# A change to a kernel

A Trainium2 kernel in Tile for eight cores. Each change is traced through the code before it is run; then its result is given, and at the end why.

## The inputs

From the reference program:

~~~python
kernel_name = 'mk_conv_seq_d1_conv_nchw256_40551f'
~~~

The reference program's inputs, by name, type and shape, before any split over the cores:

~~~text
x: bfloat16 [16, 256, 96, 96]
L0_conv_prototypes: bfloat16 [1, 16, 256]
L0_conv_pos_embed: bfloat16 [1, 256, 64, 64]
L0_conv_q_w: bfloat16 [256, 256]
L0_conv_q_b: bfloat16 [256]
L0_conv_k_w: bfloat16 [256, 256]
L0_conv_k_b: bfloat16 [256]
L0_conv_v_w: bfloat16 [256, 256]
L0_conv_v_b: bfloat16 [256]
L0_conv_out_w: bfloat16 [256, 256]
L0_conv_out_b: bfloat16 [256]
L0_conv_dw_w: bfloat16 [256, 1, 3, 3]
L0_conv_bn_g: bfloat16 [256]
L0_conv_bn_b: bfloat16 [256]
L0_conv_bn_mean: bfloat16 [256]
L0_conv_bn_var: bfloat16 [256]
L0_conv_gn_g: bfloat16 [256]
L0_conv_gn_b: bfloat16 [256]
~~~

## The kernel

This version passes the check below. Lines that stand in the diff are not repeated here, as marked.

~~~python
import numpy as np
import ml_dtypes
import concourse.bass as bass
from concourse import mybir
from concourse.expressions_rust import smax, smin
from concourse.libnrt import PhysicalAddress
from concourse.replica_groups import get_dma_mask_from_physical, logical_to_physical_core_id
BF = mybir.dt.bfloat16
F32 = mybir.dt.float32
ACT = mybir.ActivationFunctionType
ALU = mybir.AluOpType
AX = mybir.AxisListType
ET = mybir.EngineType
# ... lines 14 to 24 stand in the diff
    return {}
def _consts():
    ident = np.eye(128, dtype=np.float32)
    s0 = np.zeros((128, 98), np.float32)
    s1 = np.zeros((128, 98), np.float32)
    for w in range(96):
        s0[w, w + 1] = 1
        s1[w, w] = 1
    u6 = np.zeros((128, 96), np.float32)
    for w in range(96):
        k, r = divmod(w, 3)
        for j, v in {0: ((2 * k - 1, 1), (2 * k, 5)), 1: ((2 * k, 3), (2 * k + 1, 3)),
                     2: ((2 * k + 1, 5), (2 * k + 2, 1))}[r]:
            u6[min(max(j, 0), 63), w] += v
    e = np.zeros((128, 2, 256), np.float32)
    mo = np.zeros((128, 2), np.float32)
    for j in range(2):
        for r in range(4):
            dy = r - j
            for p in range(P):
                if 0 <= dy <= 2:
                    e[dy * 3 + 0, j, r * 16 + p] = 1
                    e[dy * 3 + 1, j, 64 + r * 16 + p] = 1
                    e[dy * 3 + 2, j, 128 + r * 16 + p] = 1
                if dy == 1:
                    mo[64 + r * 16 + p, j] = 1
    cb = np.concatenate([ident, s0, s1, u6, e.reshape(128, 512)], axis=1).astype(ml_dtypes.bfloat16)
    blk = np.kron(np.eye(4, dtype=np.float32), np.ones((32, 32), np.float32)) / (32.0 * HW)
    cf = np.concatenate([blk, mo], axis=1).astype(np.float32)
    m = np.ones((8, 14), np.float32)
    m[0, 0] = 0
    m[7, 13] = 0
    return cb, cf, m
def kernel(tc, ins, outs):
    nc = tc.nc
    out = outs[0]
    x = ins["x"]
    I = {k[len("L0_conv_"):]: v for k, v in ins.items() if k.startswith("L0_conv_")}
    cbn, cfn, mn = _consts()
    cb_d = nc.inline_tensor(cbn, name="cst_b")
    cf_d = nc.inline_tensor(cfn, name="cst_f")
    m_d = nc.inline_tensor(mn, name="cst_m")
    from contextlib import ExitStack
    with ExitStack() as es:
        sb = es.enter_context(tc.sbuf_pool(name="sb", bufs=1))
        wk = es.enter_context(tc.sbuf_pool(name="wk", bufs=2))
        pcv = es.enter_context(tc.psum_pool(name="pcv", bufs=2))
# ... lines 72 to 79 stand in the diff
        plm = sb.tile([96, SR * 16], BF, name="plm")
        PLB = sb.tile([96, 8, SR * 16], BF, name="PLB")
        cb = sb.tile([128, cbn.shape[1]], BF, name="cb")
# ... lines 83 to 142 stand in the diff
            t = wk.tile([128, n], F32, name="rt" + tag)
            nc.vector.tensor_scalar(out=y[:].bitcast(I32), in0=v.bitcast(I32), scalar1=1, scalar2=None, op0=ALU.arith_shift_right)
            nc.vector.tensor_scalar(out=y[:].bitcast(I32), in0=y[:].bitcast(I32), scalar1=-1.0, scalar2=float(0x5F3759DF), op0=ALU.mult, op1=ALU.add)
            for _ in range(3):
                nc.vector.tensor_tensor(out=t[:], in0=y[:], in1=y[:], op=ALU.mult)
                nc.vector.scalar_tensor_tensor(out=t[:], in0=t[:], scalar=-0.5, in1=v, op0=ALU.mult, op1=ALU.mult)
                nc.vector.scalar_tensor_tensor(out=y[:], in0=t[:], scalar=1.5, in1=y[:], op0=ALU.add, op1=ALU.mult)
            return y
        ones = sb.tile([1, 128], BF, name="ones")
        nc.vector.memset(ones[:], 1.0)
        kb_bc = sb.tile([128, 2, 16], BF, name="kb_bc")
        vb_bc = sb.tile([128, 2, 128], BF, name="vb_bc")
        for h in range(2):
            nc.vector.tensor_copy(out=kb_bc[:, h, :], in_=vc[:, 0, h:h + 1].broadcast_to([128, 16]))
            nc.vector.tensor_copy(out=vb_bc[:, h, :], in_=vc[:, 1, h:h + 1].broadcast_to([128, 128]))
        protT = sb.tile([128, 2, 16], BF, name="protT")
        for h in range(2):
# ... lines 160 to 166 stand in the diff
                nc.tensor.matmul(t[:], lhsT=kw[:, d, h * 128:(h + 1) * 128], rhs=qw[:, d, :], start=d == 0, stop=d == 1)
            nc.vector.tensor_copy(out=Msb[:, h, :], in_=t[:])
        AT = sb.tile([128, 2, 16], BF, name="AT")
        a0 = sb.tile([1, 16], BF, name="a0")
        for h in range(3):
            n, cs = (128, slice(h * 128, (h + 1) * 128)) if h < 2 else (1, slice(C, C + 1))
            t = pm.tile([128, 16], F32, name="pm")
            for d in range(2):
                nc.tensor.matmul(t[0:n, :], lhsT=Msb[:, d, cs], rhs=protT[:, d, :], start=d == 0, stop=False)
            for d in range(2):
                nc.tensor.matmul(t[0:n, :], lhsT=qw[:, d, cs], rhs=kb_bc[:, d, :], start=False, stop=d == 1)
            nc.vector.tensor_scalar(out=AT[:, h, :] if h < 2 else a0[:], in0=t[0:n, :], scalar1=SCALE, scalar2=None, op0=ALU.mult)
        t = pm.tile([64, 10, 16], F32, name="pm")
        for i in range(10):
            for h in range(2):
                nc.tensor.matmul(t[:, i, :], lhsT=posA[:, h, i, :], rhs=AT[:, h, :], start=h == 0, stop=False)
            nc.tensor.matmul(t[:, i, :], lhsT=ones[:, 0:64], rhs=a0[:], start=False, stop=True)
        GA = sb.tile([64, 160], BF, name="GA")
        nc.vector.tensor_copy(out=GA[:], in_=t[:].rearrange("p i q -> p (i q)"))
        t = pm.tile([96, 160], F32, name="pm")
        nc.tensor.matmul(t[:], lhsT=U6, rhs=GA[:], start=True, stop=True)
        t6 = sb.tile([96, 5, 2, 16], F32, name="t6")
        nc.vector.tensor_scalar(out=t6[:].rearrange("p a b q -> p (a b q)"), in0=t[:], scalar1=1.0 / 36, scalar2=None, op0=ALU.mult)
        t3 = sb.tile([96, 4, 16], F32, name="t3")
        nc.vector.tensor_scalar(out=t3[:], in0=t6[:, 1:5, 0, :], scalar1=3.0, scalar2=None, op0=ALU.mult)
        PLA = sb.tile([96, 15, 16], F32, name="PLA")
        plv = PLA[:].rearrange("p (k r) q -> p k r q", r=3)
        nc.vector.scalar_tensor_tensor(out=plv[:, :, 0, :], in0=t6[:, :, 0, :], scalar=5.0, in1=t6[:, :, 1, :], op0=ALU.mult, op1=ALU.add)
# ... lines 195 to 201 stand in the diff
                nc.tensor.transpose(t[:, c, :], ow[:, c, d * 128:(d + 1) * 128], ident)
            nc.scalar.copy(out=owT[:, d, :], in_=t[:].rearrange("p c q -> p (c q)"))
        M2 = sb.tile([128, 2, C], BF, name="M2")
        for h in range(2):
            t = pm.tile([128, C], F32, name="pm")
            for d in range(2):
                nc.tensor.matmul(t[:], lhsT=vw[:, d, h * 128:(h + 1) * 128], rhs=owT[:, d, :], start=d == 0, stop=d == 1)
            nc.scalar.copy(out=M2[:, h, :], in_=t[:])
        t = pm.tile([128, C], F32, name="pm")
        protR = sb.tile([128, 2, 8, 16], BF, name="protR")
        for h in range(2):
            nc.vector.tensor_copy(out=protR[:, h], in_=protT[:, h:h + 1, :].broadcast_to([128, 8, 16]))
        for d in range(2):
            nc.tensor.matmul(t[:], lhsT=protR[:, d].rearrange("p a q -> p (a q)"), rhs=M2[:, d, :], start=d == 0, stop=False)
        for d in range(2):
            nc.tensor.matmul(t[:], lhsT=vb_bc[:, d, :], rhs=owT[:, d, :], start=False, stop=False)
        nc.tensor.matmul(t[:], lhsT=ones[:], rhs=obr[:], start=False, stop=True)
        VR = sb.tile([128, C], F32, name="VR")
        nc.vector.tensor_copy(out=VR[:], in_=t[:])
        vf = sb.tile([128, len(names), 2], F32, name="vf")
        nc.vector.tensor_copy(out=vf[:], in_=vc[:])
        inv = sb.tile([128, 2], F32, name="inv")
        beta = sb.tile([128, 2], F32, name="beta")
        nc.vector.tensor_scalar(out=inv[:], in0=vf[:, 5, :], scalar1=EPS, scalar2=None, op0=ALU.add)
        nc.vector.tensor_tensor(out=inv[:], in0=rsqrt(inv[:], 2, "2")[:], in1=vf[:, 2, :], op=ALU.mult)
        nc.vector.tensor_tensor(out=beta[:], in0=inv[:], in1=vf[:, 4, :], op=ALU.mult)
        nc.vector.tensor_tensor(out=beta[:], in0=vf[:, 3, :], in1=beta[:], op=ALU.subtract)
        dws = sb.tile([128, 2, 9], BF, name="dws")
        dwT = sb.tile([9, C], BF, name="dwT")
        for h in range(2):
            nc.vector.tensor_scalar(out=dws[:, h, :], in0=dwr[:, h, :], scalar1=inv[:, h:h + 1], scalar2=None, op0=ALU.mult)
            t = pm.tile([9, 128], BF, name="pm")
            nc.tensor.transpose(t[:], dws[:, h, :], ident)
            nc.vector.tensor_copy(out=dwT[:, h * 128:(h + 1) * 128], in_=t[:])
        W1, W2, WO = [], [], []
        for j in range(2):
            w1 = sb.tile([128, C], BF, name=f"w1_{j}")
            w2_ = sb.tile([128, C], BF, name=f"w2_{j}")
            wo = sb.tile([128, C], BF, name=f"wo_{j}")
            t = pm.tile([128, 2, C], F32, name="pm")
            nc.tensor.matmul(t[:, 0, :], lhsT=E[j][:, 0:128], rhs=dwT[:], start=True, stop=True)
            nc.tensor.matmul(t[:, 1, :], lhsT=E[j][:, 128:256], rhs=dwT[:], start=True, stop=True)
            nc.vector.tensor_tensor(out=w1[:], in0=t[:, 0, :], in1=VR[:], op=ALU.mult)
            nc.vector.tensor_tensor(out=w2_[:], in0=t[:, 1, :], in1=VR[:], op=ALU.mult)
            nc.scalar.activation(out=wo[:], in_=VR[:], func=ACT.Copy, scale=mo[j])
            W1.append(w1)
            W2.append(w2_)
            WO.append(wo)
        def softmax(xt, rows, pl, attn_out, mask=None):
            n = len(rows)
            lg = pm.tile([96, n, 16], F32, name="pm")
            for r in range(n):
                for h in range(2):
                    nc.tensor.matmul(lg[:, r, :], lhsT=rows[r][h], rhs=AT[:, h, :], start=h == 0, stop=h == 1)
            L = wk.tile([96, 24, 16], F32, name="L")
            s = wk.tile([96, 24], F32, name="s")
            nc.vector.tensor_tensor(out=L[:, 0:n], in0=lg[:], in1=pl, op=ALU.add)
            nc.vector.tensor_reduce(out=s[:, 0:n], in_=L[:, 0:n], axis=AX.X, op=ALU.max)
            nc.vector.tensor_tensor(out=L[:, 0:n], in0=L[:, 0:n], in1=s[:, 0:n].unsqueeze(2).broadcast_to([96, n, 16]), op=ALU.subtract)
            nc.scalar.activation(out=L[:, 0:n], in_=L[:, 0:n], func=ACT.Exp)
            r_ = wk.tile([96, 24], F32, name="rr")
            nc.vector.tensor_reduce(out=r_[:, 0:n], in_=L[:, 0:n], axis=AX.X, op=ALU.add)
            nc.vector.reciprocal(out=r_[:, 0:n], in_=r_[:, 0:n])
            if mask is not None:
                nc.vector.tensor_tensor(out=r_[:, 0:n], in0=r_[:, 0:n], in1=mask, op=ALU.mult)
            nc.vector.tensor_tensor(out=attn_out, in0=L[:, 0:n], in1=r_[:, 0:n].unsqueeze(2).broadcast_to([96, n, 16]), op=ALU.mult)
        def im2col(attn, im, g0, ng):
            t = pm.tile([128, ng, 98], F32, name="pm")
            for g in range(ng):
                a = attn[:, 2 * (g0 + g):2 * (g0 + g) + 4, :].rearrange("p r q -> p (r q)")
                nc.tensor.matmul(t[0:64, g, :], lhsT=a, rhs=S0, start=True, stop=True)
                nc.tensor.matmul(t[64:128, g, :], lhsT=a, rhs=S1, start=True, stop=True)
            nc.scalar.copy(out=im[:, g0:g0 + ng, :], in_=t[:])
        def conv(im, h, xv, g0, ng, sums, si):
            hs = slice(h * 128, (h + 1) * 128)
            n = ng * W
            cv = pcv.tile([128, 2, 512], F32, name="cv")
            yps = []
            for j in range(2):
                yp = py.tile([128, 512], F32, name="yp")
                yps.append(yp)
                i0 = im[:, g0:g0 + ng, 0:96]
                nc.tensor.matmul(cv[:, j, 0:n], lhsT=W1[j][:, hs], rhs=i0, start=True, stop=False)
                nc.tensor.matmul(yp[:, 0:n], lhsT=ident, rhs=xv[:, g0:g0 + ng, j, :], start=True, stop=False)
                nc.tensor.matmul(cv[:, j, 0:n], lhsT=W2[j][:, hs], rhs=im[:, g0:g0 + ng, 2:98], start=False, stop=True)
                nc.tensor.matmul(yp[:, 0:n], lhsT=WO[j][:, hs], rhs=i0, start=False, stop=True)
            g = wk.tile([128, 2, 384], BF, name="g")
            nc.scalar.activation(out=g[:, :, 0:n], in_=cv[:, :, 0:n], func=ACT.Gelu, bias=beta[:, h:h + 1])
            for j in range(2):
                nc.vector.scalar_tensor_tensor(
                    out=xv[:, g0:g0 + ng, j, :], in0=yps[j][:, 0:n].rearrange("p (g w) -> p g w", w=W), scalar=1.0,
                    in1=g[:, j, 0:n].rearrange("p (g w) -> p g w", w=W), op0=ALU.mult, op1=ALU.add,
                    accum_out=sums[:, si + j:si + j + 1])
        def affine(mean, msq, hs, n, pool_pow):
            sc = wk.tile([128, 4, 2], F32, name="sc")
# ... lines 297 to 342 stand in the diff
                t = pm.tile([128, 4], F32, name="pm")
                nc.tensor.matmul(t[:], lhsT=blk, rhs=tot[:], start=True, stop=True)
                tv = t[:].rearrange("p (h k) -> p h k", k=2)
                sc = affine(tv[:, :, 0], tv[:, :, 1], slice(0, 2), 2, True)
# ... lines 347 to 442 stand in the diff
~~~

## The check

Each version is built for the chip and then run in the instruction-level simulator with its race detector on. The run must end, and the outputs must be finite and agree with the reference within bounds. A version can fail by a data race, a semaphore race, a deadlock, NaN or inf, wrong values, a read of memory that it has not written, or a refusal by the build. The simulator fills memory that was never written with NaN and refuses most reads of bytes that still belong to an earlier tile. Tile gives a tile its slot at its first write; tiles of one tag take their slots in the order in which the code first writes them, while other ready work may be reordered; a deadlock over slots is found when the kernel is built. The race detector takes semaphore waits and drains, with what follows from them, as order. Queue order serves between TensorE's matmuls and transposes, except in the row-tile case below; on another engine it does not order a compute instruction's write after an earlier compute instruction's read, whatever the distance. It also counts as data races, when nothing orders them, two engines on one PSUM bank and 32-partition quadrant, reads included; two matmuls from different row tiles of one tiling mode into one bank and quadrant; and two Pool instructions in which different Q7 cores both read or both write the same 16 partitions, the cores being counted from each operand's start partition. A wait on an engine's compute instruction covers its earlier compute instructions. Most reads of SBUF or PSUM bytes last written under another tensor's name are refused, padding included.

## Change 1, to the kernel above

~~~diff
--- before.py
+++ after.py
@@ -14,11 +14,13 @@
 NCORES = 8
 B, C, H, W, P = 16, 256, 96, 96, 16
 HW = H * W
-NA = 2
+AB = [1, 2, 3, 4, 5, 6, 7, 8, 0]
+NA = len(AB)
 SR = H // NCORES
 SP_ = SR * W
-NS = 8
+NSL = 4
 UQ = HW // 2
+DEPTH = 3
 EPS = 1e-5
 SCALE = C ** -0.5
 def input_shard_spec():
@@ -72,8 +74,8 @@
         py = es.enter_context(tc.psum_pool(name="py", bufs=2))
         pm = es.enter_context(tc.psum_pool(name="pm", bufs=2))
         pid = nc.sync.partition_id()
-        slots = [sb.tile([128, UQ], BF, name=f"slot{k}") for k in range(NS)]
-        xB = [sb.tile([128, 2, HW], BF, name=f"xB{j}") for j in range(2)]
+        slots = [sb.tile([128, HW], BF, name=f"slot{k}") for k in range(NSL)]
+        xB = sb.tile([128, 2, HW], BF, name="xB")
         xA = [sb.tile([128, 2, 14, W], BF, name=f"xA{b}") for b in range(NA)]
         stx = [sb.tile([128, 4], F32, name=f"stx{b}") for b in range(NA)]
         rst = [sb.tile([128, 8, 4], F32, name=f"rst{b}") for b in range(NA)]
@@ -83,60 +85,71 @@
         cf = sb.tile([128, cfn.shape[1]], F32, name="cf")
         mA = sb.tile([96, 14], F32, name="mA")
         prot = sb.tile([16, C], BF, name="prot")
-        kw = sb.tile([128, 2, C], BF, name="kw")
-        qw = sb.tile([128, 2, C + 1], BF, name="qw")
-        vw = sb.tile([128, 2, C], BF, name="vw")
-        ow = sb.tile([128, 2, C], BF, name="ow")
+        imB = sb.tile([128, 48, 98], BF, name="imB")
+        scratch, off = imB[:].rearrange("p a b -> p (a b)"), [0]
+        def carve(*shape):
+            n = int(np.prod(shape))
+            v = scratch[:, off[0]:off[0] + n]
+            off[0] += n + n % 2
+            if len(shape) == 2:
+                return v.rearrange("p (a b) -> p a b", b=shape[1])
+            return v.rearrange("p (a b c) -> p a b c", b=shape[1], c=shape[2])
+        kw, qw, vw, ow = carve(2, C), carve(2, C + 1), carve(2, C), carve(2, C)
+        posA = carve(2, 10, 64)
+        Msb, owT = carve(2, C + 1), carve(2, C)
         dwr = sb.tile([128, 2, 9], BF, name="dwr")
         obr = sb.tile([1, C], BF, name="obr")
-        posA = sb.tile([128, 2, 10, 64], BF, name="posA")
         names = ["k_b", "v_b", "bn_g", "bn_b", "bn_mean", "bn_var", "gn_g", "gn_b"]
         vc = sb.tile([128, len(names), 2], BF, name="vc")
         ident, S0, S1, U6 = cb[:, 0:128], cb[0:96, 128:226], cb[0:96, 226:324], cb[0:64, 324:420]
         E = [cb[0:9, 420 + 256 * j:676 + 256 * j] for j in range(2)]
         blk, mo = cf[:, 0:128], [cf[:, 128 + j:129 + j] for j in range(2)]
         xr = x.rearrange("b (h p) r w -> b p h r w", p=128)
+        xrow = x.rearrange("b c r w -> (b c r) w")
         posr = I["pos_embed"].rearrange("o (h p) i j -> (o p) h i j", p=128)
         w2 = lambda n: I[n].rearrange("(h p) e -> p h e", p=128)
         v2 = lambda n: I[n].rearrange("(h p) -> p h", p=128)
+        def load_strip(b):
+            if AB[b]:
+                src = xrow[bass.ds(pid * SR + (AB[b] * C * H - 1), C * H), :].rearrange("(h p r) w -> p h r w", p=128, r=H)
+                nc.sync.dma_start(out=xA[b][:], in_=src[:, :, 0:14, :])
+            else:
+                top = smax(pid * SR - 1, 0)
+                bot = smin(pid * SR + SR, H - 1)
+                nc.sync.dma_start(out=xA[b][:, :, 1:13, :], in_=xr[0][:, :, bass.ds(pid * SR, SR), :])
+                nc.sync.dma_start(out=xA[b][:, :, 0:1, :], in_=xr[0][:, :, bass.ds(top, 1), :])
+                nc.sync.dma_start(out=xA[b][:, :, 13:14, :], in_=xr[0][:, :, bass.ds(bot, 1), :])
+        nc.sync.dma_start(out=kw, in_=w2("k_w"))
         nc.sync.dma_start(out=prot[:], in_=I["prototypes"][0])
-        nc.sync.dma_start(out=kw[:], in_=w2("k_w"))
-        nc.sync.dma_start(out=qw[:, :, 0:C], in_=w2("q_w"))
+        nc.scalar.dma_start(out=qw[:, :, 0:C], in_=w2("q_w"))
         nc.scalar.dma_start(out=cb[:], in_=cb_d[:, :])
         with nc.allow_non_contiguous_dma("vectors"):
-            nc.gpsimd.dma_start(out=qw[:, :, C], in_=v2("q_b"))
-            for i, n in enumerate(names):
-                nc.gpsimd.dma_start(out=vc[:, i, :], in_=v2(n))
-            nc.gpsimd.dma_start(out=obr[:], in_=I["out_b"].rearrange("(o c) -> o c", o=1))
-            nc.scalar.dma_start(out=dwr[:], in_=I["dw_w"].rearrange("(h p) o a b -> p h (o a b)", p=128))
-        def load_strip(b):
-            top = smax(pid * SR - 1, 0)
-            bot = smin(pid * SR + SR, H - 1)
-            nc.sync.dma_start(out=xA[b][:, :, 1:13, :], in_=xr[b][:, :, bass.ds(pid * SR, SR), :])
-            nc.sync.dma_start(out=xA[b][:, :, 0:1, :], in_=xr[b][:, :, bass.ds(top, 1), :])
-            nc.sync.dma_start(out=xA[b][:, :, 13:14, :], in_=xr[b][:, :, bass.ds(bot, 1), :])
+            nc.scalar.dma_start(out=qw[:, :, C], in_=v2("q_b"))
+            nc.scalar.dma_start(out=vc[:, 0, :], in_=v2("k_b"))
         load_strip(0)
         nc.sync.dma_start(out=posA[:, :, 1:9, :], in_=posr[:, :, bass.ds(pid * 8, 8), :])
         nc.sync.dma_start(out=posA[:, :, 0:1, :], in_=posr[:, :, bass.ds(smax(pid * 8 - 1, 0), 1), :])
         nc.sync.dma_start(out=posA[:, :, 9:10, :], in_=posr[:, :, bass.ds(smin(pid * 8 + 8, 63), 1), :])
-        nc.scalar.dma_start(out=vw[:], in_=w2("v_w"))
-        nc.scalar.dma_start(out=ow[:], in_=w2("out_w"))
+        nc.sync.dma_start(out=mA[:], in_=m_d[bass.ds(pid, 1), :].broadcast_to([96, 14]))
+        nc.scalar.dma_start(out=vw, in_=w2("v_w"))
+        nc.scalar.dma_start(out=ow, in_=w2("out_w"))
+        with nc.allow_non_contiguous_dma("vectors"):
+            nc.scalar.dma_start(out=dwr[:], in_=I["dw_w"].rearrange("(h p) o a b -> p h (o a b)", p=128))
+            for i, n in enumerate(names):
+                if i:
+                    nc.scalar.dma_start(out=vc[:, i, :], in_=v2(n))
+            nc.scalar.dma_start(out=obr[:], in_=I["out_b"].rearrange("(o c) -> o c", o=1))
         nc.scalar.dma_start(out=cf[:], in_=cf_d[:, :])
-        nc.sync.dma_start(out=mA[:], in_=m_d[bass.ds(pid, 1), :].broadcast_to([96, 14]))
-        load_strip(1)
-        zc = sb.tile([128, 1], F32, name="zc")
+        for b in range(1, NA):
+            load_strip(b)
         mhalf = sb.tile([128, 2], F32, name="mhalf")
         nc.vector.memset(mhalf[:], -0.5)
-        nc.vector.memset(zc[:], 0.0)
-        nc.gpsimd.memset(xB[1][:, 0, :].bitcast(F32), 0.0)
-        nc.scalar.copy(out=xB[1][:, 1, :].bitcast(F32), in_=zc[:].broadcast_to([128, HW // 2]))
-        for j in range(2):
-            bid = pid + NA if j == 0 else smin(pid + (NA + 7), B - 1)
-            bsrc = xr.rearrange("b p h r w -> b p h (r w)")[bass.ds(bid, 1)]
-            kw_ = {} if j == 0 else dict(cond=pid > 0)
-            for q in range(4):
-                cs = slice(q * 24 * W, (q + 1) * 24 * W)
-                nc.sync.dma_start(out=xB[j][:, :, cs], in_=bsrc[:, :, :, cs].rearrange("o p h f -> (o p) h f"), **kw_)
+        for h in range(2):
+            nc.gpsimd.memset(xB[:, h, :].bitcast(F32), 0.0)
+        bsrc = xr.rearrange("b p h r w -> b p h (r w)")[bass.ds(pid + (NA - 1), 1)]
+        for q in range(4):
+            cs = slice(q * 24 * W, (q + 1) * 24 * W)
+            nc.sync.dma_start(out=xB[:, :, cs], in_=bsrc[:, :, :, cs].rearrange("o p h f -> (o p) h f"), cond=pid > 0)
         def rsqrt(v, n, tag):
             I32 = mybir.dt.int32
             y = wk.tile([128, n], F32, name="ry" + tag)
@@ -160,7 +173,6 @@
             t = pm.tile([128, 16], BF, name="pm")
             nc.tensor.transpose(t[:], prot[:, h * 128:(h + 1) * 128], ident[0:16, 0:16])
             nc.vector.tensor_copy(out=protT[:, h, :], in_=t[:])
-        Msb = sb.tile([128, 2, C + 1], BF, name="Msb")
         for h in range(2):
             t = pm.tile([128, C + 1], F32, name="pm")
             for d in range(2):
@@ -195,7 +207,6 @@
         nc.vector.scalar_tensor_tensor(out=plv[:, :, 1, :], in0=t6[:, :, 1, :], scalar=5.0, in1=t6[:, :, 0, :], op0=ALU.mult, op1=ALU.add)
         nc.vector.scalar_tensor_tensor(out=plv[:, 0:4, 2, :], in0=t6[:, 0:4, 1, :], scalar=3.0, in1=t3[:], op0=ALU.mult, op1=ALU.add)
         nc.vector.tensor_copy(out=plm[:], in_=PLA[:, 1:13, :].rearrange("p r q -> p (r q)"))
-        owT = sb.tile([128, 2, C], BF, name="owT")
         for d in range(2):
             t = pm.tile([128, 2, 128], BF, name="pm")
             for c in range(2):
@@ -297,46 +308,56 @@
             m, v, a, b_ = (sc[:, k, 0:n] for k in range(4))
             nc.vector.tensor_copy(out=m, in_=mean)
             nc.vector.tensor_tensor(out=v, in0=m, in1=m, op=ALU.mult)
-            nc.vector.tensor_tensor(out=v, in0=msq, in1=v, op=ALU.subtract)
-            nc.vector.tensor_scalar(out=v, in0=v, scalar1=0.0, scalar2=EPS, op0=ALU.max, op1=ALU.add)
+            nc.vector.scalar_tensor_tensor(out=v, in0=msq, scalar=EPS, in1=v, op0=ALU.add, op1=ALU.subtract)
             if pool_pow:
+                nc.gpsimd.tensor_scalar(out=v, in0=v, scalar1=EPS, scalar2=None, op0=ALU.max)
                 nc.gpsimd.tensor_tensor(out=a, in0=v, in1=mhalf[:, 0:n], op=ALU.pow)
                 r = a
             else:
+                nc.vector.tensor_scalar(out=v, in0=v, scalar1=EPS, scalar2=None, op0=ALU.max)
                 r = rsqrt(v, n, str(n))[:]
             nc.vector.tensor_tensor(out=a, in0=r, in1=vf[:, 6, hs], op=ALU.mult)
             nc.vector.tensor_tensor(out=b_, in0=m, in1=a, op=ALU.mult)
             nc.vector.tensor_tensor(out=b_, in0=vf[:, 7, hs], in1=b_, op=ALU.subtract)
             return sc
-        junk = sb.tile([128, 24 * W], BF, name="junk")
+        junk = sb.tile([128, SP_], BF, name="junk")
         yA = [xA[b][:, :, 1:13, :].rearrange("p h r w -> p h (r w)") for b in range(NA)]
-        nsem = 1 + NA + 2 * NS + 7 * 2 * NA
+        NU = 2 * NA
+        NSUB = 2 * NSL
         grp = [list(range(8))]
+        nsem = 1 + NA + 4 + NSL + NU + 2 * NSUB
         with tc.collective(replica_groups=grp, shared_outs=[PLB[:], *(r[:] for r in rst), *(s[:] for s in slots)], sems=nsem) as cc:
-            s_pl = cc.sems[0]
-            s_st = cc.sems[1:1 + NA]
-            s_slot = cc.sems[1 + NA:1 + NA + NS]
-            s_credit = cc.sems[1 + NA + NS:1 + NA + 2 * NS]
-            s_a = cc.sems[1 + NA + 2 * NS:]
+            it = iter(cc.sems)
+            take = lambda n: [next(it) for _ in range(n)]
+            s_pl, = take(1)
+            s_st, s_first, s_land, s_open = take(NA), take(4), take(NSL), take(NU)
+            s_sub, s_credit = take(NSUB), take(NSUB)
             inc = cc.remote_dma_broadcast_einops(PLB[:], plm[:], remote_sem=s_pl, repeat="R p f -> S p R f")
             cc.wait_inc(s_pl, inc, acquire=[PLB[:]])
-            attnA, imA, sumA = [], [], []
-            for b in range(NA):
-                at = sb.tile([96, 14, 16], BF, name=f"attnA{b}")
+            outr = out.rearrange("b (h p) r w -> b h p (r w)", p=128)
+            def route(arm, to):
+                src = arm.pa.phys
+                dst = logical_to_physical_core_id(arm.logical - arm.logical % 8 + to)
+                pa = PhysicalAddress.from_phys(dst, node_id=arm.node_id_4)
+                return dict(pid=pa.pnc, routing_id=pa.rid), get_dma_mask_from_physical(src % 128, dst)
+            def mask_from(arm, frm):
+                src = logical_to_physical_core_id(arm.logical - arm.logical % 8 + frm)
+                return get_dma_mask_from_physical(src, arm.pa.phys % 128)
+            def attend(b):
+                at = wk.tile([96, 14, 16], BF, name="attnA", bufs=3)
                 softmax(xA[b], [[xA[b][:, h, r, :] for h in range(2)] for r in range(14)], PLA[:, 0:14, :], at[:], mask=mA[:])
-                attnA.append(at)
-            for b in range(NA):
-                im = sb.tile([128, 6, 98], BF, name=f"imA{b}")
-                im2col(attnA[b], im, 0, 3)
-                im2col(attnA[b], im, 3, 3)
-                sums = sb.tile([128, 8], F32, name=f"sumA{b}")
-                for h in range(2):
-                    xv = xA[b][:, h, 1:13, :].rearrange("p (g j) w -> p g j w", j=2)
-                    for q in range(2):
-                        conv(im, h, xv, 3 * q, 3, sums, h * 4 + q * 2)
-                    nc.scalar.activation(out=junk[:, 0:SP_], in_=xA[b][:, h, 1:13, :].rearrange("p r w -> p (r w)"), func=ACT.Square,
-                                         accum_out=stx[b][:, 2 * h + 1:2 * h + 2])
-                    nc.vector.tensor_reduce(out=stx[b][:, 2 * h:2 * h + 1], in_=sums[:, 4 * h:4 * h + 4], axis=AX.X, op=ALU.add)
+                return at
+            def columns(at):
+                im = wk.tile([128, 6, 98], BF, name="imA")
+                im2col(at, im, 0, 3)
+                im2col(at, im, 3, 3)
+                return im
+            def strip_half(b, im, h, sums):
+                xv = xA[b][:, h, 1:13, :].rearrange("p (g j) w -> p g j w", j=2)
+                for q in range(2):
+                    conv(im, h, xv, 3 * q, 3, sums, h * 4 + q * 2)
+                nc.scalar.activation(out=junk[:], in_=yA[b][:, h, :], func=ACT.Square, accum_out=stx[b][:, 2 * h + 1:2 * h + 2])
+                nc.vector.tensor_reduce(out=stx[b][:, 2 * h:2 * h + 1], in_=sums[:, 4 * h:4 * h + 4], axis=AX.X, op=ALU.add)
             def finish_strip(b):
                 tot = wk.tile([128, 4], F32, name="tot")
                 nc.vector.tensor_reduce(out=tot[:], in_=rst[b][:].rearrange("p r k -> p k r"), axis=AX.X, op=ALU.add)
@@ -347,96 +368,115 @@
                 for h in range(2):
                     nc.vector.tensor_scalar(out=yA[b][:, h, :], in0=yA[b][:, h, :],
                                             scalar1=sc[:, 2, h:h + 1], scalar2=sc[:, 3, h:h + 1], op0=ALU.mult, op1=ALU.add)
-            outr = out.rearrange("b (h p) r w -> b h p (r w)", p=128)
-            def route(arm, to):
-                src = arm.pa.phys
-                dst = logical_to_physical_core_id(arm.logical - arm.logical % 8 + to)
-                pa = PhysicalAddress.from_phys(dst, node_id=arm.node_id_4)
-                return dict(pid=pa.pnc, routing_id=pa.rid), get_dma_mask_from_physical(src % 128, dst)
-            def mask_from(arm, frm):
-                src = logical_to_physical_core_id(arm.logical - arm.logical % 8 + frm)
-                return get_dma_mask_from_physical(src, arm.pa.phys % 128)
-            def landing(b, h, r):
-                return slots[(2 * b + h) * 2 + r // 4][:, (r % 4) * SP_:(r % 4 + 1) * SP_]
-            def arm_strip(arm, b):
+            def stats_send(b):
+                inc = cc.remote_dma_broadcast_einops(rst[b][:], stx[b][:], remote_sem=s_st[b], repeat="R p f -> S p R f")
+                cc.wait_inc(s_st[b], inc, acquire=[rst[b][:]])
+            strips = lambda u: slots[u % NSL][:, SP_:8 * SP_]
+            def open_slot(b):
+                for u in (2 * b, 2 * b + 1):
+                    if u >= NSL:
+                        inc = cc.remote_sem_update_broadcast(s_open[u], release=[strips(u)]).ins.remote_sem_inc()
+                        cc.wait_inc(s_open[u], inc, block_collective=True)
+            def arrivals(arm):
+                return sum(mask_from(arm, r).bit_count() for r in range(1, 8))
+            def arm_strip(arm, b, stores):
+                rank = arm.logical % 8
+                npc = 2 if b == 0 else 1
+                n = SP_ // npc
+                if rank:
+                    to, m = route(arm, 0)
+                for h in range(2):
+                    u = 2 * b + h
+                    land = slots[u % NSL][:, SP_:8 * SP_].rearrange("p (r f) -> p r f", r=7)
+                    if rank:
+                        for k in range(npc):
+                            cc.remote_dma(land[:, rank - 1, k * n:(k + 1) * n], yA[b][:, h, k * n:(k + 1) * n],
+                                          remote_sem=s_first[2 * h + k] if b == 0 else s_land[u % NSL], dma_engine_mask=m, **to)
+                    else:
+                        o = outr[AB[b], h]
+                        store(stores, o[:, 0:SP_], yA[b][:, h, :])
+                        for k in range(npc):
+                            src = land[:, :, k * n:(k + 1) * n]
+                            cc.wait_inc(s_first[2 * h + k] if b == 0 else s_land[u % NSL], arrivals(arm), acquire=[src])
+                            store(stores, o[:, SP_:].rearrange("p (r f) -> p r f", r=7)[:, :, k * n:(k + 1) * n], src)
+            def store(stores, dst, src):
+                ins = nc.sync.dma_start(out=dst, in_=src)
+                if len(stores) >= DEPTH:
+                    tc.add_manual_dep(ins.ins, stores[-DEPTH].ins.name,
+                                      mybir.DependencyInfo(mybir.DependencyClass.Sync, mybir.DependencyReason.DATA),
+                                      reason="few stores queued, so that a slot's release is not behind them")
+                stores.append(ins)
+            units = [(h, s, q) for h in range(2) for s in (1, 4, 2, 6, 3, 5, 7) for q in range(2)]
+            def arm_units(arm, stores):
                 rank = arm.logical % 8
                 if rank:
                     to, m = route(arm, 0)
-                    for h in range(2):
-                        cc.remote_dma(landing(b, h, rank), yA[b][:, h, :],
-                                      remote_sem=s_a[(b * 2 + h) * 7 + rank - 1], dma_engine_mask=m, **to)
-                else:
-                    for h in range(2):
-                        for r in range(8):
-                            if r == 0:
-                                src = yA[b][:, h, :]
-                            else:
-                                src = landing(b, h, r)
-                                cc.wait_inc(s_a[(b * 2 + h) * 7 + r - 1], mask_from(arm, r).bit_count(), acquire=[src])
-                            nc.sync.dma_start(out=outr[b, h][:, r * SP_:(r + 1) * SP_], in_=src)
-            units = [(0, h, s, q) for h in range(2) for s in (0, 1, 4, 2, 6, 3, 5, 7) for q in range(2)]
-            units += [(1, h, s, q) for h in range(2) for s in (1, 4, 2, 6, 3, 5) for q in range(2)]
-            remote = [u for u in units if u[2]]
-            def arm_units(arm):
-                rank = arm.logical % 8
-                if rank:
-                    to, m = route(arm, 0)
-                    for v, (j, h, s, q) in enumerate(remote):
-                        if s != rank:
-                            continue
-                        cc.wait_inc(s_credit[v % NS], 1, block_collective=True)
-                        cc.remote_dma(slots[v % NS][:], xB[j][:, h, q * UQ:(q + 1) * UQ], remote_sem=s_slot[v % NS], dma_engine_mask=m, **to)
-                else:
-                    v = 0
-                    for j, h, s, q in units:
-                        src = xB[j][:, h, q * UQ:(q + 1) * UQ]
-                        if s:
-                            to, m = route(arm, s)
-                            src = slots[v % NS][:]
-                            cc.remote_sem_update(s_credit[v % NS], dma_engine_mask=m & -m, release=[src], **to)
-                            cc.wait_inc(s_slot[v % NS], mask_from(arm, s).bit_count(), acquire=[src])
-                            v += 1
-                        bid = s + (NA if j == 0 else NA + 7)
-                        nc.sync.dma_start(out=outr[bid, h][:, q * UQ:(q + 1) * UQ], in_=src)
-            def stats_send(b):
-                inc = cc.remote_dma_broadcast_einops(rst[b][:], stx[b][:], remote_sem=s_st[b], repeat="R p f -> S p R f")
-                cc.wait_inc(s_st[b], inc, acquire=[rst[b][:]])
-            stats_send(0)
-            finish_strip(0)
+                for v, (h, s, q) in enumerate(units):
+                    k = v % NSUB
+                    land = slots[k // 2][:, (k % 2) * UQ:(k % 2 + 1) * UQ]
+                    if rank == s:
+                        cc.wait_inc(s_credit[k], 1, block_collective=True)
+                        cc.remote_dma(land, xB[:, h, q * UQ:(q + 1) * UQ], remote_sem=s_sub[k], dma_engine_mask=m, **to)
+                    elif not rank:
+                        to, m = route(arm, s)
+                        cc.remote_sem_update(s_credit[k], dma_engine_mask=m & -m, release=[land], **to)
+                        cc.wait_inc(s_sub[k], mask_from(arm, s).bit_count(), acquire=[land])
+                        store(stores, outr[s + (NA - 1), h][:, q * UQ:(q + 1) * UQ], land)
+            def send_strip(b):
+                open_slot(b)
+                for arm in tc.SwitchCoreId([ET.Pool, ET.SP]):
+                    arm_strip(arm, b, [])
+            at = attend(0)
+            im = columns(at)
+            ats = {}
+            for b in range(NA):
+                sums = wk.tile([128, 8], F32, name="sumA")
+                strip_half(b, im, 0, sums)
+                strip_half(b, im, 1, sums)
+                stats_send(b)
+                if b == 0:
+                    ats.update({k: attend(k) for k in (1, 2)})
+                elif b == 2:
+                    ats.update({k: attend(k) for k in (3, 4, 5)})
+                elif b == 5:
+                    ats.update({k: attend(k) for k in (6, 7, 8)})
+                if b + 1 < NA:
+                    im = columns(ats[b + 1])
+                if b:
+                    finish_strip(b - 1)
+                if 1 <= b <= 5:
+                    send_strip(b - 1)
+            finish_strip(NA - 1)
+            at = sb.tile([96, 98, 16], BF, name="attnB")
+            nc.vector.memset(at[:, 0:1, :], 0.0)
+            nc.vector.memset(at[:, 97:98, :], 0.0)
+            pl = PLB[:].rearrange("p a (r q) -> p (a r) q", q=16)
+            for q in range(4):
+                rows = [[xB[:, h, r * W:(r + 1) * W] for h in range(2)] for r in range(24 * q, 24 * q + 24)]
+                softmax(xB, rows, pl[:, 24 * q:24 * q + 24, :], at[:, 1 + 24 * q:25 + 24 * q, :])
+            for g in range(12):
+                im2col(at, imB, 4 * g, 4)
+            for h in range(2):
+                sums = wk.tile([128, 24], F32, name="sums")
+                sq = wk.tile([128, 8], F32, name="sq")
+                st2 = wk.tile([128, 2], F32, name="st2")
+                xv = xB[:, h, :].rearrange("p (g j w) -> p g j w", j=2, w=W)
+                for g in range(12):
+                    conv(imB, h, xv, 4 * g, 4, sums, 2 * g)
+                    if g % 3 == 2:
+                        for q in range(g // 3 * 2, g // 3 * 2 + 2):
+                            nc.scalar.activation(out=junk[:], in_=xB[:, h, q * SP_:(q + 1) * SP_], func=ACT.Square,
+                                                 accum_out=sq[:, q:q + 1])
+                nc.vector.tensor_reduce(out=st2[:, 0:1], in_=sums[:], axis=AX.X, op=ALU.add)
+                nc.vector.tensor_reduce(out=st2[:, 1:2], in_=sq[:], axis=AX.X, op=ALU.add)
+                t = pm.tile([128, 2], F32, name="pm")
+                nc.tensor.matmul(t[:], lhsT=blk, rhs=st2[:], start=True, stop=True)
+                sc = affine(t[:, 0:1], t[:, 1:2], slice(h, h + 1), 1, True)
+                for q in range(2):
+                    cs = slice(q * UQ, (q + 1) * UQ)
+                    nc.vector.tensor_scalar(out=xB[:, h, cs], in0=xB[:, h, cs], scalar1=sc[:, 2, 0:1], scalar2=sc[:, 3, 0:1],
+                                            op0=ALU.mult, op1=ALU.add)
+            for b in range(5, NA):
+                send_strip(b)
             for arm in tc.SwitchCoreId([ET.Pool, ET.SP]):
-                arm_strip(arm, 0)
-            stats_send(1)
-            finish_strip(1)
-            for j in range(2):
-                at = sb.tile([96, 98, 16], BF, name="attnB")
-                nc.vector.memset(at[:, 0:1, :], 0.0)
-                nc.vector.memset(at[:, 97:98, :], 0.0)
-                im = sb.tile([128, 48, 98], BF, name="imB")
-                pl = PLB[:].rearrange("p a (r q) -> p (a r) q", q=16)
-                for q in range(4):
-                    rows = [[xB[j][:, h, r * W:(r + 1) * W] for h in range(2)] for r in range(24 * q, 24 * q + 24)]
-                    softmax(xB[j], rows, pl[:, 24 * q:24 * q + 24, :], at[:, 1 + 24 * q:25 + 24 * q, :])
-                for g in range(12):
-                    im2col(at, im, 4 * g, 4)
-                for h in range(2):
-                    sums = wk.tile([128, 24], F32, name="sums")
-                    sq = wk.tile([128, 4], F32, name="sq")
-                    st2 = wk.tile([128, 2], F32, name="st2")
-                    xv = xB[j][:, h, :].rearrange("p (g j w) -> p g j w", j=2, w=W)
-                    for q in range(4):
-                        for g in range(3):
-                            conv(im, h, xv, 4 * (3 * q + g), 4, sums, 2 * (3 * q + g))
-                        nc.scalar.activation(out=junk[:], in_=xB[j][:, h, q * 24 * W:(q + 1) * 24 * W], func=ACT.Square,
-                                             accum_out=sq[:, q:q + 1])
-                    nc.vector.tensor_reduce(out=st2[:, 0:1], in_=sums[:], axis=AX.X, op=ALU.add)
-                    nc.vector.tensor_reduce(out=st2[:, 1:2], in_=sq[:], axis=AX.X, op=ALU.add)
-                    t = pm.tile([128, 2], F32, name="pm")
-                    nc.tensor.matmul(t[:], lhsT=blk, rhs=st2[:], start=True, stop=True)
-                    sc = affine(t[:, 0:1], t[:, 1:2], slice(h, h + 1), 1, False)
-                    for q in range(2):
-                        cs = slice(q * UQ, (q + 1) * UQ)
-                        nc.vector.tensor_scalar(out=xB[j][:, h, cs], in0=xB[j][:, h, cs], scalar1=sc[:, 2, 0:1], scalar2=sc[:, 3, 0:1],
-                                                op0=ALU.mult, op1=ALU.add)
-            for arm in tc.SwitchCoreId([ET.Pool, ET.SP]):
-                arm_strip(arm, 1)
-                arm_units(arm)
+                arm_units(arm, [])
~~~

### Trace

1. Inventory of the diff, in order.
 - Constants: `AB` is nine strip batches, `NA=9`, `NSL=4`, `DEPTH=3`.
 - Buffers: `slots` become 4×[128,9216] bf16, there is one `xB`, and nine each of `xA`, `stx`, `rst`.
 - Scratch: `kw,qw,vw,ow,posA,Msb,owT` are carved from `imB`.
 - Loads: `load_strip` uses a flat row view, and the vectors move to the scalar queue. `zc` goes. The `xB` load is conditional on `pid > 0`.
 - `affine`: EPS is folded in and the clamp runs on Pool.
 - Collective: the semaphores are re-partitioned, with `open_slot`, `store` with manual dependencies, and strips interleaved with sends. `xB` is processed once, then the last strips and units are sent.

2. Space. Slots: 4×18432 = 73728 bytes, equal to 8×9216. `xA` grows by 7×5376 = 37632 and `xB` shrinks by 36864. The carved tiles save 8712 and `junk` saves 2304. `rst` and `attnA` add under 2 KiB before padding. The total falls. PSUM pools are unchanged: 4+2+2 banks.

3. Does the carve fit, and are its bytes legal? The sizes are 512, 514, 512, 512, 1280, 514, 512 = 4356 elements, against 48·98 = 4704. Offsets stay even. Each reader's bytes have a writer: `kw`, both parts of `qw`, `vw`, `ow` and three `posA` row pieces by DMA, `Msb` and `owT` by engine copies. `qw[:, :, C]` still gets `q_b`. All are views of one tile name, so no read crosses tensor names. Later `im2col(at, imB, 4 * g, 4)` writes those bytes, and Tile orders a write after tracked readers of the same tile. Groups 0..47 are all written before `conv` needs them.

4. Strip loads. For `AB[b]=1`, pid 0 the start row is 24575: row 0 of the strip is the row before each channel. For AB=8, pid 7 the slice ends at 196608−1+84+24576 = 221267, below 393216. Does the neighbouring channel's row leak in? Rows 0 and 13 serve only the softmax. At pid 0 row 0 and pid 7 row 13 `mA` is 0, and the values are finite, so attention there is 0 as with clamped rows. AB=0 would start at −1, and takes the `smax/smin` branch instead.

5. Batch coverage. Strips give 0..8. `xB` holds pid+8, so ranks 1..7 give 9..15, stored at `outr[s + (NA - 1), h]`. Rank 0 skips the load, but both halves were set by `nc.gpsimd.memset(xB[:, h, :].bitcast(F32), 0.0)`, so its softmax and norm run on finite data that is never stored.

6. `affine`. `msq` is PSUM and `v` is SBUF: one PSUM tensor input, legal on VectorE. The value is max(msq+EPS−m², EPS), equal to max(var,0)+EPS apart from rounding. Pool's clamp and pow touch only SBUF, from partition 0, so each core keeps its partitions. Tile supplies the VectorE/Pool waits.

7. Tag rotation. `attnA` has three slots. attend(0) takes 0, 1 and 2 take the rest. At b=2, attend(3,4,5) reuse slots whose readers were columns(0), columns(1) at b=0 and columns(2) at b=1, all earlier in code. At b=5, 6..8 reuse slots consumed by b=4. `imA` alternates two slots: columns(b+1) needs the im of strip b−1, already consumed. No slot cycle. Each attend(k) precedes `strip_half(k)`, so it reads unmodified rows.

8. Statistics. `sumA` columns h·4+q·2+j cover 0..7. For `xB`, g=2 follows 24 rows = 2304 elements and writes `sq` 0,1; g=11 writes 6,7. All eight exist before the reduction. `sums` fills 0..23.

9. Semaphore count: 1+9+4+4+18+8+8 = 52, and `nsem` = 1+9+4+4+18+16 = 52. `s_open[0..3]` stay idle.

10. Strip traffic. b=0: slots 0,1, each half in two pieces on `s_first[2h+k]`, seven senders, wait for the sum of their masks. b=1: slots 2,3 on `s_land[2],[3]`. b=2: u=4,5 reuse slots 0,1 and first use `s_land[0],[1]`. b=4: u=8 uses `s_land[0]` again. Can a u=8 increment meet the u=4 wait? A sender must pass `s_open[8]`, which includes rank 0's update with `release=[strips(u)]`; that follows rank 0's stores from the slot, which follow the u=4 wait. Closed. The last, u=16,17, repeat the pattern. One wait covers seven senders only at the full sum, so a partial arrival cannot satisfy it.

11. Could the open handshake hang? Every core runs the same order: finish(b−1), open, arm. At send 2, rank 0's release needs the stores of strip 0, which need sends made two switches earlier on every core. Nothing in strip 0's send depends on `s_open[4]`. Pool may be held there, but its later pow operations are not what the release needs. The last sends 5..8 follow the same order.

12. Is s_land's expected count kept correctly over several switches, where only rank 0's arm waits? The bookkeeping of `wait_inc` is not printed. The old arms already waited unequally and repeatedly on `s_slot`, though within one switch. This stays a residual uncertainty, not a fault shown by the lines.

13. `store`. With three earlier stores in the list, the new one depends on `stores[-3]`, which is earlier in the same arm. Lists are fresh per arm, so no edge crosses arms. The edges point backward in time if the first argument is the dependent instruction, which the name-only second argument suggests; that is no cycle.

14. Units. v = 14h+2i+q, 28 units, sub-slot k=v%8. v=0 uses slot 0's first half, which overlaps strip bytes 1152.. of u=16; `release=[land]` covers exactly `land`, so the stores of u=16 come first. v=8 goes to the same half only after v=0's store. The last, v=27, uses k=3. On a sender, i gives k=2i%8 for h=0 and (2i+6)%8 for h=1, so each credit semaphore is met at most once per core. For `s_sub`, the next sender waits on a credit behind the previous wait and store. As the Trainium skill's DMA page states, intermediate counts prove nothing; here the full mask count is awaited.

15. Weighing. The riskiest new access is a remote strip write into a reused slot while rank 0 still stores from it. `cc.remote_sem_update_broadcast(s_open[u], release=[strips(u)])` with the blocking wait closes it, and the credits close the units. What remains is library behaviour not visible here. The forecast is that the version will pass; if it does not, a semaphore or deadlock problem across the switches is the likeliest cause.

Verdict before the run: it passes the check (chance of passing: 69 in 100).

### Result

The version passed the check.

## Why change 1 passed

A near version failed with a semaphore race:

~~~text
concourse.bass_interp.WorkerRaceCondition: Worker process crashed during simulation: 1 (exit code 1)
Worker 1 raised bass_rust.SemaphoreRace: Pool (I-86515) clears semaphore 123:collective_22_88 from 32 to 0 but is not ordered after these increments of it, which may then land after it:
core 6 (I-4722) (incremented it to 2)
core 5 (I-4722) (incremented it to 4)
core 2 (I-4722) (incremented it to 6)
core 4 (I-4722) (incremented it to 8)
core 1 (I-4722) (incremented it to 10)
core 7 (I-4722) (incremented it to 12)
core 3 (I-4722) (incremented it to 14)
core 0 (I-4722) (incremented it to 16)
~~~

From that version to this one:

~~~diff
--- before.py
+++ after.py
@@ -374,9 +374,11 @@
             strips = lambda u: slots[u % NSL][:, SP_:8 * SP_]
             def open_slot(b):
-                return [(s_open[u], cc.remote_sem_update_broadcast(s_open[u], release=[strips(u)]).ins.remote_sem_inc())
-                        for u in (2 * b, 2 * b + 1)] if 2 * b >= NSL else [None, None]
+                for u in (2 * b, 2 * b + 1):
+                    if u >= NSL:
+                        inc = cc.remote_sem_update_broadcast(s_open[u], release=[strips(u)]).ins.remote_sem_inc()
+                        cc.wait_inc(s_open[u], inc, block_collective=True)
             def arrivals(arm):
                 return sum(mask_from(arm, r).bit_count() for r in range(1, 8))
-            def arm_strip(arm, b, opened, stores):
+            def arm_strip(arm, b, stores):
                 rank = arm.logical % 8
                 npc = 2 if b == 0 else 1
@@ -388,6 +390,4 @@
                     land = slots[u % NSL][:, SP_:8 * SP_].rearrange("p (r f) -> p r f", r=7)
                     if rank:
-                        if opened[h]:
-                            cc.wait_inc(*opened[h], block_collective=True)
                         for k in range(npc):
                             cc.remote_dma(land[:, rank - 1, k * n:(k + 1) * n], yA[b][:, h, k * n:(k + 1) * n],
@@ -424,7 +424,7 @@
                         store(stores, outr[s + (NA - 1), h][:, q * UQ:(q + 1) * UQ], land)
             def send_strip(b):
-                opened = open_slot(b)
+                open_slot(b)
                 for arm in tc.SwitchCoreId([ET.Pool, ET.SP]):
-                    arm_strip(arm, b, opened, [])
+                    arm_strip(arm, b, [])
             at = attend(0)
             im = columns(at)
~~~

The place most easily broken is a slot's second use. `remote_sem_update_broadcast(s_open[u], release=[strips(u)])` sends to all eight cores, rank 0 included, so every core must also wait for the count. Here `cc.wait_inc(s_open[u], inc, block_collective=True)` stands in `open_slot`, before the switch. Each core, rank 0 too, therefore runs a Pool wait before its later sends and signals. `release=[strips(u)]` puts rank 0's stores from the slot ahead of its signal.

In the near version the wait stood in `arm_strip` under `if rank:`. Rank 0 received the signals but its arm waited for none. The join of a switch pads an arm that announces less. The message fits this: eight cores raise the semaphore by 2 each to 16, yet Pool clears it from 32. The other 16 is the join's padding of rank 0's arm, which announces nothing where the other arms announce 16. The padding can meet the count in place of the remote signals, so it leaves the eight increments unordered. The message does not print `s_open`. If the 22 in the semaphore's name is its index, the order of the `take` calls makes it `s_open[4]`, the first one in use, and the differing lines move only this wait.

The deciding rule, from the tool facts and the message, is that a core receiving remote increments must itself wait for them before the semaphore is cleared. `s_land` and `s_first` may be waited for in rank 0's arm alone, because only rank 0 receives them.

On a chip. No chip run of this version is shown, and a pass in the simulator leaves that open.

The trace in hindsight. The forecast was right. Step 10 decided it, through the release and the blocking wait on `s_open[8]`, with step 14 for the credits. It credits that wait with protecting the slot, but never says that rank 0, itself a receiver, needs to run it too; that is the point the near version shows. Step 12 left waits in one arm open. The run settles that for `s_land`, whose increments reach only the core that waits. Step 13's direction of the manual dependency was a guess; the pass fits it. Step 14 has one wrong unit: the strip region begins at element 1152 of the slot, which is byte 2304, and the overlap it argues from holds.

To carry over. When a wait for a broadcast signal is moved into or out of a per-core switch, list every core that receives the increments, the sender included, and check that each one runs the wait on its own path.
